# A change to a kernel

A Trainium2 kernel in raw Bass. Each change is traced through the code before it is run; then its result is given, and at the end why.

## The inputs

From the reference program:

~~~python
kernel_name = 'mk_metaformer_d1_conv_nchw256_r4_e692e5'
~~~

The reference program's inputs, by name, type and shape:

~~~text
x: float32 [16, 64, 32, 32]
L0_conv_w1: float32 [64, 64, 2, 3]
L0_conv_gamma1: float32 [64]
L0_conv_beta1: float32 [64]
L0_conv_mean1: float32 [64]
L0_conv_var1: float32 [64]
L0_conv_w2: float32 [64, 64, 2, 3]
L0_conv_gamma2: float32 [64]
L0_conv_beta2: float32 [64]
L0_conv_mean2: float32 [64]
L0_conv_var2: float32 [64]
L0_ffn_gate_w: float32 [64, 16]
L0_ffn_gate_b: float32 [16]
L0_ffn_w1: float32 [16, 64, 128]
L0_ffn_w2: float32 [16, 64, 128]
L0_ffn_w3: float32 [16, 128, 64]
~~~

## The kernel

This version passes the check below. Parts that the changes do not touch are left out, as marked.

~~~python
from contextlib import ExitStack
import concourse.bass as bass
from concourse import mybir
ALU = mybir.AluOpType
ACT = mybir.ActivationFunctionType
AX = mybir.AxisListType
F32 = mybir.dt.float32
F32R = mybir.dt.float32r
BF16 = mybir.dt.bfloat16
F16 = mybir.dt.float16
U32 = mybir.dt.uint32
I32 = mybir.dt.int32
P = 128
# ... lines 14 to 19 left out
LINES = 20
PER_LINE = 4
def times(a, b):
    if a == 0 or b == 0:
        return 0
    return (0, 1, 2, 3)[1 + (a - 1 + b - 1) % 3]
def expert_on(line, place):
# ... lines 27 to 33 stand in the diff
    B, C, H, W = x.shape
    E, D, HID = ffn_w1.shape
    _, _, KH, KW = w1.shape
    HW = H * W
    PAIRS = B // 2
    CW = 512
    CH = HW // CW
    ROWS = CW // W
    TPC = CW // P
    TILES = 2 * CH * TPC
    TOKENS = B * HW
    PAGES = TOKENS // P + LINES - 1
    BY = 4
    GROUPS = -(-PAGES // BY)
    STRIDE = 2 * D
    PAYLOADS = 4
    LOADS = 8
# ... lines 51 to 57 left out
    pages = nc.dram_tensor("pages", [GROUPS * BY * P, ROW], F32, kind="Internal").ap()
    results = nc.dram_tensor("results", [TOKENS, D], F32, kind="Internal").ap()
    with ExitStack() as ctx:
        def sb(name, shape, dt):
            return ctx.enter_context(nc.sbuf_tensor(name, shape, dt))
        def bank(name, cols=CW):
            return ctx.enter_context(nc.psum_tensor(name, [P, cols], F32))
        def sem(name):
            return ctx.enter_context(nc.semaphore(name))
# ... lines 67 to 86 left out
        rank_int = sb("rank_int", [P, E], I32)
        place_int = sb("place_int", [P, 1], I32)
        place_bits = sb("place_bits", [P, 8], I32)
        place = sb("place", [P, 8], F32)
        counted = sb("counted", [P, 8], I32)
        counted_f = sb("counted_f", [P, 8], F32)
# ... lines 93 to 99 stand in the diff
        up_w = sb("up_w", [P, E, 2, HID], F32R)
        down_raw = sb("down_raw", [P, E, D], F32)
        down_w = sb("down_w", [P, E, STRIDE], F16)
        blank = up_w[:, :, :, :].rearrange("p e m h -> p (e m h)").bitcast(F32)[:, 0:37 * ROW]
        blank = blank.rearrange("p (r w) -> p r w", w=ROW)
# ... lines 105 to 108 left out
        scales = sb("scales", [P, 2], F32)
# ... lines 110 to 117 left out
        rstd = sb("rstd", [P, 2, TILES], F32)
# ... lines 119 to 134 left out
        chosen = sb("chosen", [P, TILES, E], BF16)
        by_x = sb("by_x", [P, TILES, PER_LINE], F32)
        sided = sb("sided", [P, TILES, PER_LINE], F32)
        chosen_t = sb("chosen_t", [P, 2, P], BF16)
# ... lines 139 to 147 stand in the diff
        payload = [sb(f"payload{i}", [P, TILES, ROW], F32) for i in range(PAYLOADS)]
        filled_int = sb("filled_int", [P, LINES], I32)
        left_int = sb("left_int", [P, LINES], I32)
        left_b = sb("left_b", [P, LINES], BF16)
# ... lines 152 to 158 stand in the diff
        back = sb("back", [P, LINES], F32)
        base_old = sb("base_old", [P, LINES], F32)
        page_in = [sb(f"page_in{i}", [P, BY, D + ROW], F32) for i in range(LOADS)]
        xs_hi = [sb(f"xs_hi{i}", [P, CW], F32R) for i in range(2)]
# ... lines 163 to 174 left out
        turn = [bank(f"turn{i}") for i in range(2)]
# ... lines 176 to 182 left out
        count_ps = lines[:, 0:TILES * LINES].rearrange("p (t l) -> p t l", l=LINES)
        rank_ps = lines[:, 0:(TILES + 1) * LINES].rearrange("p (t l) -> p t l", l=LINES)
        table_link = sem("table_link")
        bn_in, gate_in, conv_in, down_in = sem("bn_in"), sem("gate_in"), sem("conv_in"), sem("down_in")
        up_in = [sem(f"up_in{m}") for m in range(2)]
        x_loaded = [sem(f"x_loaded{i}") for i in range(2)]
        blanked = sem("blanked")
# ... lines 190 to 196 stand in the diff
        guessed = [sem(f"guessed{n}") for n in range(2)]
        refined = [sem(f"refined{n}") for n in range(2)]
        weights_placed = sem("weights_placed")
        widened, norm_ready, x_ln_ready = sem("widened"), sem("norm_ready"), sem("x_ln_ready")
        conv1_ready, relu1_ready, conv1_read = sem("conv1_ready"), sem("relu1_ready"), sem("conv1_read")
        conv2_ready, conv2_read, relu_ready, x2_ready = sem("conv2_ready"), sem("conv2_read"), sem("relu_ready"), sem("x2_ready")
        centered2, squared2, copied2 = sem("centered2"), sem("squared2"), sem("copied2")
        var2_ready, var2_read, rstd2_ready = sem("var2_ready"), sem("var2_read"), sem("rstd2_ready")
        turned_ready, channels_ready = sem("turned_ready"), sem("channels_ready")
        gate_ready, gate_read, route_link = sem("gate_ready"), sem("gate_read"), sem("route_link")
        gap_ready, gap_done = sem("gap_ready"), sem("gap_done")
        chosen_ready, chosen_turned, chosen_read = sem("chosen_ready"), sem("chosen_turned"), sem("chosen_read")
        counts_ready, hot_ready, ranks_ready, slots_ready = sem("counts_ready"), sem("hot_ready"), sem("ranks_ready"), sem("slots_ready")
        scattered = [sem(f"scattered{i}") for i in range(PAYLOADS)]
        page_loaded = [sem(f"page_loaded{i}") for i in range(LOADS)]
        rows_turned, xs_hi_ready, xs_ready = sem("rows_turned"), sem("xs_hi_ready"), sem("xs_ready")
        up_ready, silu_done, hidden_done = sem("up_ready"), sem("silu_done"), sem("hidden_done")
        scaled_done = sem("scaled_done")
        hidden_turned, hi_done, lo_done = sem("hidden_turned"), sem("hi_done"), sem("lo_done")
        down_done, low_read, result_ready = sem("down_done"), sem("low_read"), sem("result_ready")
        returned = [sem(f"returned{i}") for i in range(LOADS)]
        result_loaded = [sem(f"result_loaded{q}") for q in range(PAIRS)]
# ... lines 219 to 227 stand in the diff
        def pages_of(g):
            return min(BY, PAGES - BY * g)
        def groups_of_pair(q):
            return -(-(TILES * (q + 1) + LINES - 1) // BY)
        EARLY = PAIRS - 2
        back_step = {TILES * q + 54 + 2 * c: (q, c) for q in range(EARLY) for c in range(CH)}
        last_down = {BY * g + pages_of(g) + LAG: g for g in range(GROUPS)}
        @block.sync
        def _(sp):
# ... lines 237 to 241 left out
            sp.dma_start(conv_raw[0:C, :], w1.rearrange("o c i j -> o (c i j)")).then_inc(conv_in, 16)
            sp.dma_start(conv_raw[C:P, :], w2.rearrange("o c i j -> o (c i j)")).then_inc(conv_in, 16)
            for i, v in enumerate((gamma1, beta1, mean1, var1, gamma2, beta2, mean2, var2)):
                sp.dma_start(bn_rows[i:i + 1, :], v.rearrange("(one c) -> one c", one=1)).then_inc(bn_in, 16)
            sp.wait_ge(pool_made, PM_GATE)
            for half in range(2):
                sp.dma_start(gate_mat[half * D:(half + 1) * D, half, :], gate_w).then_inc(gate_in, 16)
# ... lines 249 to 254 left out
            sp.dma_start(down_raw[:, :, :], ffn_w3.rearrange("e h d -> h e d")).then_inc(down_in, 16)
# ... lines 256 to 268 left out
            for g in range(GROUPS):
# ... lines 270 to 272 left out
                rows = pages[g * BY * P:(g * BY + n) * P, :].rearrange("(n p) w -> p n w", p=P)
# ... lines 274 to 290 left out
            for c in range(CH):
                half = slice(c * TILES // 2, (c + 1) * TILES // 2)
                sp.dma_start(result_in[(PAIRS - 1) % 2][:, half, :], result_rows(PAIRS - 1)[:, half, :])\
                    .then_inc(last_loaded[c], 16)
            for i in range(OUTS):
                sp.wait_ge(stored[i], sum(16 if q < EARLY else 16 * CH for q in range(i, PAIRS, OUTS)))
        @block.gpsimd
        def _(pool):
            pool.memset(ident[:, :], 0.0).then_inc(pool_made, 1)
            pool.memset(mean_mat[:, :], 0.0).then_inc(pool_made, 1)
            pool.wait_ge(pool_made, 2)
            pool.affine_select(out=ident[:, :], in_=ident[:, :], compare_op=ALU.not_equal, fill=1.0,
                               base=0, pattern=[[-1, P]], channel_multiplier=1).then_inc(pool_made, 1)
            for half in range(2):
                pool.wait_ge(pool_made, PM_IDENT + half)
                pool.memset(mean_mat[half * C:(half + 1) * C, half * C:(half + 1) * C], 1.0 / C)\
                    .then_inc(pool_made, 1)
            pool.wait_ge(pool_made, 5)
            pool.memset(mean_col[:, :], 0.0).then_inc(pool_made, 1)
            pool.memset(minus_half[:, :], -0.5).then_inc(pool_made, 1)
            pool.wait_ge(pool_made, 7)
            pool.memset(mean_col[0:C, 0:1], 1.0 / C).then_inc(pool_made, 1)
            pool.wait_ge(pool_made, 8)
            pool.memset(mean_col[C:P, 1:2], 1.0 / C).then_inc(pool_made, 1)
            pool.wait_ge(pool_made, 9)
            pool.memset(gate_mat[:, :, :], 0.0).then_inc(pool_made, 1)
            pool.iota(rank_int[:, :], [[-1, E]], base=E, channel_multiplier=0).then_inc(pool_made, 1)
            pool.wait_ge(pool_made, PM_GATE)
            pool.iota(place_int[:, :], [[0, 1]], base=0, channel_multiplier=1).then_inc(pool_made, 1)
            pool.iota(counted[:, :], [[1, 8]], base=0, channel_multiplier=0).then_inc(pool_made, 1)
            pool.iota(token_int[:, :], [[1, TILES]], base=0, channel_multiplier=TILES).then_inc(pool_made, 1)
            pool.memset(upper[:, :], 1.0).then_inc(pool_made, 1)
# ... lines 323 to 336 stand in the diff
                        out=pages, out_offset=bass.IndirectOffsetOnAxis(ap=slot_int[q % PAYLOADS][:, t:t + 1], axis=0),
                        in_=payload[q % PAYLOADS][:, t, :], in_offset=None)\
                        .then_inc(scattered[q % PAYLOADS], 16)
            for q in range(PAIRS):
                scatter(q)
            for n in range(PAGES):
# ... lines 343 to 345 left out
                pool.indirect_dma_start(
# ... lines 347 to 349 left out
                    bounds_check=TOKENS - 1, oob_is_err=False).then_inc(returned[g % LOADS], 16)
        @block.scalar
        def _(act):
            act.preload_act_table_set("natural_log_exp_and_others")
            act.wait_ge(dve_made, 1)
            act.activation(warm[:, 1:2], warm[:, 0:1], ACT.Copy).then_inc(signed, 1)
# ... lines 356 to 380 left out
            def root(n, q):
# ... lines 382 to 388 left out
                act.activation(guess[:, n, :], log_var[:, n, :], ACT.Exp, scale=-0.5).then_inc(guessed[n], 1)
            def wide(c, q):
# ... lines 391 to 393 left out
                half = TILES // 2
                act.activation(rstd_wide[:, c * half:(c + 1) * half, :],
                               rstd[:, 0, c * half:(c + 1) * half].unsqueeze(2).to_broadcast([P, half, C]), ACT.Copy)\
                    .then_inc(widened, 1)
# ... lines 398 to 415 left out
                    if q == PAIRS - 1:
                        act.wait_ge(var2_ready, q)
                act.activation(sq[:, cols(c)], cen[c], ACT.Square).then_inc(squared2, 1)
            def copy2(c, q):
# ... lines 420 to 425 stand in the diff
                    act.wait_ge(weights_placed, q)
                act.activation(gap_tanh[:, :], gap[:, :], ACT.Tanh, scale=0.5).then_inc(gap_done, 1)
            def chosen_copy(q):
                act.wait_ge(chosen_turned, q + 1)
                if q:
                    act.wait_ge(counts_ready, q)
                act.activation(chosen_t[:, :, :].rearrange("p a n -> p (a n)"), chosen_ps, ACT.Square)\
                    .then_inc(chosen_read, 1)
            def make_hi(m):
                if m == 0:
# ... lines 436 to 446 stand in the diff
                if 0 <= b < PAIRS:
                    for c in range(CH):
                        square2(c, b)
# ... lines 450 to 458 left out
                if a < PAIRS:
                    for c in range(CH):
                        sign(c, a)
                    for c in range(CH):
# ... lines 463 to 468 stand in the diff
                    for c in range(CH):
                        relu(c, s)
                if a < PAIRS:
# ... lines 472 to 478 left out
            def rows_high(g):
                act.wait_ge(rows_turned, g + 1)
                if g >= 2:
                    act.wait_ge(up_ready, BY * (g - 1))
                width = pages_of(g) * P
                act.activation(xs_hi[g % 2][:, 0:width], small[:, 0:width], ACT.Copy).then_inc(xs_hi_ready, 1)
            def silu(n):
# ... lines 486 to 492 left out
                for j in range(SCALED):
                    last = act.activation(scaled[n % 2][:, j * HID:(j + 1) * HID],
                                          up[n % 2][:, (2 * j + 1) * HID:(2 * j + 2) * HID], ACT.Copy,
                                          scale=page_in[g % LOADS][:, k, D + AT_WEIGHT + j:D + AT_WEIGHT + j + 1])
                last.then_inc(scaled_done, 1)
# ... lines 498 to 524 left out
        def _(pe):
            def transpose_taps():
                pe.wait_ge(taps_signed, 2)
                turned_taps = turn[0][:, :].bitcast(BF16)
                for t in range(len(TAPS)):
                    last = pe.transpose(turned_taps[:, t * P:(t + 1) * P],
# ... lines 531 to 536 left out
            def center(c, q):
# ... lines 538 to 543 left out
                for half in range(2):
                    at = slice(c * CW + half * CW // 2, c * CW + (half + 1) * CW // 2)
                    last = pe.matmul(cen[c][:, half * CW // 2:(half + 1) * CW // 2], center_mat[:, :],
                                     x_in[q % 2][:, at], start=True, stop=True)
                last.then_inc(centered, 1)
            def center2(c, q):
# ... lines 550 to 553 left out
                for half in range(2):
                    at = slice(c * CW + half * CW // 2, c * CW + (half + 1) * CW // 2)
                    last = pe.matmul(cen[c][:, half * CW // 2:(half + 1) * CW // 2], center_mat[:, :],
                                     x2[:, q, at], start=True, stop=True)
                last.then_inc(centered2, 1)
            def conv(which, c, q):
# ... lines 560 to 567 left out
                for t, (i, j) in enumerate(TAPS):
                    last = pe.matmul(cv[c], conv_w[:, which, t, :],
# ... lines 570 to 572 left out
            def variance(n, q):
# ... lines 574 to 582 left out
                for j in range(TILES // 2):
                    last = pe.matmul(var_ps[n][:, 2 * j:2 * j + 2], sq[:, j * P:(j + 1) * P], mean_col[:, :],
                                     start=True, stop=True)
                last.then_inc((var_ready, var2_ready)[n], 1)
            def norm(c, q):
# ... lines 588 to 592 left out
                for t in range(TPC):
                    j = c * TPC + t
                    last = pe.transpose(turn[c][:, t * P:(t + 1) * P],
                                        rstd_wide[:, 2 * j:2 * j + 2, :].rearrange("p a c -> p (a c)"), ident[:, :])
                last.then_inc(norm_ready, 1)
            def turn_channels(c, q):
# ... lines 599 to 602 left out
                for t in range(TPC):
                    j = c * TPC + t
                    last = pe.transpose(turn[c][:, t * P:(t + 1) * P], xc2[:, j * P:(j + 1) * P], ident[:, :])
                last.then_inc(turned_ready, 1)
            def gate(q):
                pe.wait_ge(var2_read, q + 1)
                for j in range(TILES // 2):
                    last = pe.matmul(gate_ps[:, j * 2 * E:(j + 1) * 2 * E], xc2[:, j * P:(j + 1) * P],
                                     gate_mat[:, :, :].rearrange("p a e -> p (a e)"), start=True, stop=True)
                last.then_inc(gate_ready, 1)
            def turn_chosen(q):
# ... lines 614 to 616 left out
                for half in range(2):
                    last = pe.transpose(chosen_ps[:, half * P:(half + 1) * P],
# ... lines 619 to 621 left out
            def count(q):
                pe.wait_ge(chosen_read, q + 1)
                for half in range(2):
                    last = pe.matmul(lines[:, half * 8 * LINES:(half + 1) * 8 * LINES], chosen_t[:, half, :],
                                     incident[:, :, :].rearrange("p t l -> p (t l)"), start=True, stop=True)
                last.then_inc(counts_ready, 1)
            def rank(q):
# ... lines 629 to 632 left out
                for s in range(1, TILES + 1):
                    last = pe.matmul(rank_ps[:, s:TILES + 1, :], ones_b[:, :], line_hot[:, 0:TILES + 1 - s, :],
# ... lines 635 to 637 left out
            for t in range(PAIRS + 3):
# ... lines 639 to 666 left out
                if a < PAIRS:
                    if a == 0:
                        pe.wait_ge(pool_made, PM_GATE)
                        pe.wait_ge(dve_made, DM_TWICE + 1)
                        pe.wait_ge(weights_made, 1)
# ... lines 672 to 681 left out
            def turn_rows(g):
                pe.wait_ge(page_loaded[g % LOADS], 32 * (g // LOADS + 1))
                if g:
                    pe.wait_ge(xs_ready, g)
                for k in range(pages_of(g)):
# ... lines 687 to 697 stand in the diff
                if k == 0:
                    pe.wait_ge(xs_ready, g + 1)
                if n >= 2:
                    pe.wait_ge(hidden_done, n - 1)
                weights = up_w[:, :, :, :].rearrange("p e m h -> p (e m h)")
                for j, e in enumerate(experts):
# ... lines 704 to 706 left out
                    last = pe.matmul(target, xs_lo[g % 2][:, k * P:(k + 1) * P], weights[:, bass.ds(e * 2, 2 * HID)],
                                     start=False, stop=True)
                last.then_inc(up_ready, 1)
            def turn_hidden(n):
# ... lines 711 to 717 left out
                for j in range(PER_LINE):
                    last = pe.transpose(turn[n % 2][:, j * P:(j + 1) * P], hidden[n % 3][:, j * P:(j + 1) * P],
                                        ident[:, :])
                last.then_inc(hidden_turned, 1)
            def down_product(n, experts):
# ... lines 723 to 728 left out
                at = k * 2 * D
                for j, e in enumerate(experts):
                    pe.matmul(lines[:, at:at + 2 * D], hidden_hi[n % 3][:, j * P:(j + 1) * P],
                              weights[:, bass.ds(e, 2 * D)], start=(j == 0), stop=False, skip_group_check=True)
                    last = pe.matmul(lines[:, at:at + D], hidden_lo[n % 3][:, j * P:(j + 1) * P],
                                     weights[:, bass.ds(e, D)], start=False, stop=(j == PER_LINE - 1),
                                     skip_group_check=True)
                last.then_inc(down_done, 1)
            def turn_back(c, q, target):
                pe.wait_ge(result_loaded[q] if q < PAIRS - 1 else last_loaded[c], 16)
                for t in range(TPC):
                    j = c * TPC + t
                    last = pe.transpose(target[:, t * P:(t + 1) * P],
                                        result_in[q % 2][:, 2 * j:2 * j + 2, :].rearrange("p a d -> p (a d)"),
                                        ident[:, :])
                last.then_inc(back_ready, 1)
            pe.wait_ge(weights_made, WM_LARGEST)
            pe.wait_ge(channels_ready, CH * PAIRS)
            pe.transpose(turn[0][0:3, 0:P], largest[:, :], ident[:, :]).then_inc(reduced, 1)
# ... lines 748 to 753 stand in the diff
                if n < PAGES:
                    up_product(n, experts[n])
                if n % BY == 1 and n // BY + 1 < GROUPS:
                    turn_rows(n // BY + 1)
# ... lines 758 to 771 left out
        def _(dve):
# ... lines 773 to 775 left out
            dve.memset(blank[:, :, AT_TOKEN:AT_TOKEN + 1].bitcast(I32), NOWHERE).then_inc(tables_made, 1)
            dve.wait_ge(pool_made, PM_MEAN - 1)
            dve.tensor_copy(ident_b[:, :], ident[:, :]).then_inc(dve_made, 1)
            dve.tensor_tensor(center_mat[:, :], ident[:, :], mean_mat[:, :], ALU.subtract).then_inc(dve_made, 1)
# ... lines 780 to 783 left out
            dve.wait_ge(pool_made, PM_GATE)
            dve.tensor_copy(first_rank[:, :], rank_int[:, :]).then_inc(dve_made, 1)
            raw = bn_raw[:, :].rearrange("p (k v) -> p k v", k=2)
            def batch_norms(part):
# ... lines 788 to 792 left out
                if part == 1:
                    dve.wait_ge(bn_turned, 1)
                    dve.tensor_copy(bn_raw[:, :], turn[1][:, 0:8]).then_inc(dve_made, 1)
                    dve.wait_ge(dve_made, DM_TWICE + 1)
                    dve.tensor_scalar(bn_tmp[:, :, 0:1], raw[:, :, 3:4], EPS_BN, None, ALU.add).then_inc(dve_made, 1)
                    return
                dve.wait_ge(pool_made, PM_BN)
                dve.tensor_tensor(bn[:, :, 0:1], bn_tmp[:, :, 0:1], raw[:, :, 0:1], ALU.mult).then_inc(dve_made, 1)
                dve.wait_ge(dve_made, DM_EPS + 1)
                dve.tensor_tensor(bn_tmp[:, :, 1:2], raw[:, :, 2:3], bn[:, :, 0:1], ALU.mult).then_inc(dve_made, 1)
                dve.wait_ge(dve_made, DM_EPS + 2)
                dve.tensor_tensor(bn[:, :, 1:2], raw[:, :, 1:2], bn_tmp[:, :, 1:2], ALU.subtract).then_inc(dve_made, 1)
                dve.wait_ge(dve_made, DM_ALL)
            def place_taps():
# ... lines 807 to 810 left out
                for half in range(2):
                    rows = slice(half * C, (half + 1) * C)
                    for k in range(2):
                        last = dve.tensor_copy(conv_w[rows, k, :, rows], turned_taps[rows, :, k, :])
                last.then_inc(weights_made, 1)
            def make_tables():
                dve.wait_ge(pool_made, PM_TABLES)
                dve.tensor_copy(upper_b[:, :], upper[:, :])
                dve.memset(ones_b[:, :], 1.0)
                dve.memset(line_hot[:, TILES:TILES + 1, :], 0.0)
# ... lines 821 to 831 stand in the diff
                    .then_inc(tables_made, 1)
                dve.tensor_scalar(place_bits[:, 5:6], place_int[:, :], 4, None, ALU.logical_shift_right)\
                    .then_inc(tables_made, 1)
                dve.wait_ge(tables_made, 6)
# ... lines 836 to 839 left out
                dve.tensor_scalar(place[:, 2:3], place[:, 4:5], 3.0, None, ALU.is_equal).then_inc(tables_made, 1)
                dve.wait_ge(tables_made, 8)
                dve.tensor_reduce(place[:, 3:4], place[:, 0:3], AX.X, ALU.add).then_inc(tables_made, 1)
# ... lines 843 to 845 left out
            def more_tables():
                link = table_link
                y, one, two = place_bits[:, 0:1], place_bits[:, 4:5], place_bits[:, 6:7]
# ... lines 849 to 851 left out
                dve.tensor_tensor(place_bits[:, 3:4], place_bits[:, 2:3], one, ALU.bitwise_xor).then_inc(link, 1)
# ... lines 853 to 860 left out
                dve.tensor_tensor(on_tile[:, :], place[:, 5:6].to_broadcast([P, 8]), counted_f[:, :],
                                  ALU.is_equal).then_inc(link, 1)
# ... lines 863 to 866 left out
            def find_largest(m):
# ... lines 868 to 873 left out
                dve.tensor_reduce(largest[:, m:m + 1], source, AX.X, ALU.max, apply_absolute_value=True)\
                    .then_inc(weights_made, 1)
            def scale_weights():
                def then(ins, count):
                    ins.then_inc(weights_made, 1)
                    dve.wait_ge(weights_made, count)
                dve.wait_ge(reduced, 1)
                dve.tensor_reduce(largest_of[:, :], turn[0][0:3, 0:P], AX.X, ALU.max).then_inc(spread_ready, 1)
                dve.wait_ge(spread_ready, 1)
                dve.tensor_scalar(largest_on[:, :], ident[0:3, 0:3], largest_of[:, 0:1], None, ALU.mult)\
                    .then_inc(spread_ready, 1)
                dve.wait_ge(reduced, 2)
                then(dve.tensor_scalar(largest[:, :], turn[1][:, 0:3], LEAST_WEIGHT, None, ALU.max), 5)
                then(dve.tensor_tensor(largest[:, 1:2], largest[:, 0:1], largest[:, 1:2], ALU.mult), 6)
                then(dve.reciprocal(scales[:, :], largest[:, 1:3]), 7)
                then(dve.tensor_scalar(scales[:, 0:1], scales[:, 0:1], 2.0 ** 14 / D ** 2, None, ALU.mult), 8)
                then(dve.tensor_scalar(scales[:, 1:2], scales[:, 1:2], 2.0 ** 14, None, ALU.mult), 9)
                then(dve.tensor_scalar(scales[:, :].bitcast(U32), scales[:, :].bitcast(U32), EXPONENT_BITS, None,
# ... lines 892 to 910 stand in the diff
                links += 1
                ins.then_inc(route_link, 1)
            def settled(back=0):
                dve.wait_ge(route_link, links - back)
            def spread(a, n):
                return a.unsqueeze(2).to_broadcast([P, TILES, n])
            def x_norm(c, q):
                dve.wait_ge(norm_ready, CH * q + c + 1)
                dve.wait_ge(copied, CH * q + c + 1)
                dve.tensor_tensor(x_ln[:, cols(c)], turn[c][:, :], xc[:, cols(c)], ALU.mult).then_inc(x_ln_ready, 1)
            def conv2(c, q):
                dve.wait_ge(conv2_ready, CH * q + c + 1)
                dve.wait_ge(x_ln_ready, CH * q + c + 1)
                dve.scalar_tensor_tensor(out=bn_sum[:, cols(c)], in0=cv[c], scalar=bn[:, 1, 0:1],
                                         in1=x_ln[:, cols(c)], op0=ALU.mult, op1=ALU.add).then_inc(conv2_read, 1)
            def residual(c, q):
                dve.wait_ge(relu_ready, CH * q + c + 1)
                dve.tensor_tensor(x2[:, q, cols(c)], x_in[q % 2][:, cols(c)], bn_sum[:, cols(c)], ALU.add)\
# ... lines 929 to 936 stand in the diff
                dve.wait_ge(refined[n], q + 1)
                dve.scalar_tensor_tensor(out=slack[:, n, :], in0=var_ps[n], scalar=eps, in1=slack[:, n, :],
                                         op0=ALU.add, op1=ALU.mult).then_inc((var_read, var2_read)[n], 1)
# ... lines 940 to 955 stand in the diff
                then(dve.tensor_reduce(best[:, n, :], logits[:, :, :], AX.X, ALU.max))
                if n == 1:
                    settled()
                    dve.tensor_tensor(gap[:, :], best[:, 0, :], best[:, 1, :], ALU.subtract).then_inc(gap_ready, 1)
                settled()
                then(dve.tensor_tensor(match[:, :, :], logits[:, :, :], spread(best[:, n, :], E), ALU.is_equal))
                settled()
                then(dve.tensor_tensor(key[:, :, :], match[:, :, :], ranks(), ALU.mult))
                settled()
                then(dve.tensor_reduce(best[:, 2 + n, :], key[:, :, :], AX.X, ALU.max))
                settled()
                then(dve.tensor_tensor(pick[:, :, :], key[:, :, :], spread(best[:, 2 + n, :], E), ALU.is_equal))
# ... lines 968 to 973 stand in the diff
                then(dve.tensor_tensor(logits[:, :, :], logits[:, :, :],
                                       gate_bias[:, :].unsqueeze(1).to_broadcast([P, TILES, E]), ALU.add))
            def first_choice():
                settled()
# ... lines 978 to 980 left out
            def second_choice(q):
# ... lines 982 to 985 left out
                dve.tensor_tensor(chosen[:, :, :], pick1[:, :, :], pick2[:, :, :], ALU.subtract).then_inc(chosen_ready, 1)
# ... lines 987 to 991 left out
            def find_line(q):
                dve.wait_ge(counts_ready, q + 1)
                if q:
                    dve.wait_ge(ranks_ready, q)
                dve.tensor_scalar(line_hot[:, 0:TILES, :], count_ps, 1.5, None, ALU.is_ge).then_inc(hot_ready, 1)
            def line_parts(q):
# ... lines 998 to 1022 stand in the diff
                                  by_x[:, :, :], ALU.mult).then_inc(weights_placed, 1)
            def paging(q):
                total = rank_ps[:, TILES, :]
# ... lines 1026 to 1030 left out
                settled()
                then(dve.tensor_tensor(full[:, :], filled_int[:, :], left_int[:, :], ALU.subtract))
                then(dve.tensor_scalar(now[:, :], left_int[:, :], 0.0, None, ALU.is_gt))
                settled()
                then(dve.tensor_tensor(added[:, :], now[:, :], was[:, :], ALU.subtract))
                settled()
# ... lines 1037 to 1050 stand in the diff
                settled()
                then(dve.scalar_tensor_tensor(out=base_old[:, :], in0=filled_int[:, :], scalar=float(P),
                                              in1=back[:, :], op0=ALU.is_lt, op1=ALU.mult))
                settled()
                then(dve.tensor_tensor(base_old[:, :], base_old[:, :], offset[:, :], ALU.add))
                settled()
                then(dve.tensor_tensor(base[:, :], base_old[:, :], full[:, :], ALU.add))
            def slots(q):
# ... lines 1059 to 1068 left out
                then(dve.tensor_tensor(rank_old[:, :, :], rank_old[:, :, :], line_hot[:, 0:TILES, :], ALU.mult))
                settled()
                then(dve.tensor_reduce(slot[:, :], rank_old[:, :, :], AX.X, ALU.add))
                then(dve.tensor_copy(left_b[:, :], left_int[:, :]))
                settled(1)
                if q >= PAYLOADS:
# ... lines 1075 to 1080 stand in the diff
            batch_norms(2)
            make_tables()
            more_tables()
            for t in range(PAIRS + 4):
# ... lines 1085 to 1089 left out
                if 0 <= r < PAIRS:
                    first_choice()
                if 0 <= b < PAIRS:
                    newton(1, b)
# ... lines 1094 to 1101 stand in the diff
                if 0 <= s < PAIRS:
                    for c in range(CH):
                        conv2(c, s)
                    for c in range(CH):
                        residual(c, s)
                if a < PAIRS:
                    newton(0, a)
                if 0 <= r < PAIRS:
                    find_line(r)
                    line_parts(r)
# ... lines 1112 to 1117 stand in the diff
            for m in range(3):
                make_low(m)
            def rows_low(g):
                width = pages_of(g) * P
                dve.wait_ge(xs_hi_ready, g + 1)
                dve.tensor_tensor(xs_lo[g % 2][:, 0:width], small[:, 0:width], xs_hi[g % 2][:, 0:width].bitcast(F32),
                                  ALU.subtract).then_inc(xs_ready, 1)
            def hide(n):
# ... lines 1126 to 1130 left out
                for j in range(SCALED, PER_LINE):
                    at = slice(j * HID, (j + 1) * HID)
# ... lines 1133 to 1137 left out
                dve.tensor_tensor(hidden[n % 3][:, 0:SCALED * HID], scaled[n % 2][:, 0:SCALED * HID],
                                  act_s[n % 2][:, 0:SCALED * HID], ALU.mult).then_inc(hidden_done, 1)
# ... lines 1140 to 1143 left out
            def add_halves(g):
                n = pages_of(g)
                dve.wait_ge(low_read, g + 1)
                if g >= LOADS:
                    dve.wait_ge(returned[g % LOADS], 16 * BY * (g // LOADS))
# ... lines 1149 to 1192 left out
~~~

## The check

Each version is built for the chip and then run in the instruction-level simulator with its race detector on. The run must end, and the outputs must be finite and agree with the reference within bounds. A version can fail by a data race, a semaphore race, a deadlock, NaN or inf, wrong values, a read of memory that it has not written, or a refusal by the build. The simulator fills memory that was never written with NaN and refuses most reads of bytes that still belong to an earlier tile.

## Change 1, to the kernel above

~~~diff
--- before.py
+++ after.py
@@ -27,7 +27,7 @@
     if line >= 16:
         return 4 * (line - 16) + place
     return 4 * place + (times(line // 4, place) ^ (line % 4))
-AT_OFFSET, AT_WEIGHT, AT_TOKEN, ROW = 64, 68, 72, 76
+AT_WEIGHT, AT_TOKEN, ROW = 64, 68, 72
 NOWHERE = 1 << 20
 def metaformer_kernel(nc, x, w1, gamma1, beta1, mean1, var1, w2, gamma2, beta2, mean2, var2,
                       gate_w, gate_b, ffn_w1, ffn_w2, ffn_w3, out):
@@ -93,7 +93,11 @@
         on_line = sb("on_line", [P, LINES], F32)
         on_tile = sb("on_tile", [P, 8], F32)
         incident = sb("incident", [P, 8, LINES], BF16)
-        codes = sb("codes", [P, LINES], F32)
+        expert_of = sb("expert_of", [P, PER_LINE, LINES], F32)
+        line_int = sb("line_int", [P, LINES], I32)
+        line_number = sb("line_number", [P, LINES], F32)
+        page_row_int = sb("page_row_int", [P, 2], I32)
+        page_row = sb("page_row", [P, 2], F32)
         token_int = sb("token_int", [P, TILES], I32)
         both_eps = sb("both_eps", [P, 2], F32)
         up_raw = sb("up_raw", [P, 2, E, HID], F32)
@@ -139,9 +143,6 @@
         by_y = sb("by_y", [P, TILES, PER_LINE], F32)
         line_hot = sb("line_hot", [P, TILES + 1, LINES], BF16)
         upright = sb("upright", [P, TILES], F32)
-        coded = sb("coded", [P, TILES, LINES], F32)
-        code = sb("code", [P, TILES], F32)
-        code_int = sb("code_int", [P, TILES], I32)
         rank_old = sb("rank_old", [P, TILES, LINES], F32)
         slot = sb("slot", [P, TILES], F32)
         slot_int = [sb(f"slot_int{i}", [P, TILES], U32) for i in range(PAYLOADS)]
@@ -152,7 +153,15 @@
         full = sb("full", [P, LINES], F32)
         begun = [sb(f"begun{i}", [P, LINES], F32) for i in range(2)]
         added = sb("added", [P, LINES], F32)
-        summed = sb("summed", [P, 1 + LINES], F32)
+        opened = sb("opened", [P, PAIRS, 1 + LINES], F32)
+        reached = sb("reached", [P, 2, PAIRS * (1 + LINES)], F32)
+        total_reached = sb("total_reached", [P, 2], F32)
+        pairs_behind = sb("pairs_behind", [P, 2], F32)
+        line_of = sb("line_of", [P, 2], F32)
+        on_page = sb("on_page", [P, 2, LINES], F32)
+        expert_on_page = sb("expert_on_page", [P, 2, PER_LINE, LINES], F32)
+        roster_f = sb("roster_f", [P, 2, PER_LINE], F32)
+        roster = sb("roster", [P, 2, PER_LINE], I32)
         all_one = sb("all_one", [P, LINES], F32)
         offset = sb("offset", [P, LINES], F32)
         base = sb("base", [P, LINES], F32)
@@ -190,7 +199,7 @@
         pool_made, dve_made, tables_made = sem("pool_made"), sem("dve_made"), sem("tables_made")
         taps_signed, taps_turned, bn_turned = sem("taps_signed"), sem("taps_turned"), sem("bn_turned")
         weights_made, hi_made, lo_made, reduced = sem("weights_made"), sem("hi_made"), sem("lo_made"), sem("reduced")
-        spread_ready = sem("spread_ready")
+        spread_ready, roster_made, experts_set = sem("spread_ready"), sem("roster_made"), sem("experts_set")
         centered, signed, squared, copied = sem("centered"), sem("signed"), sem("squared"), sem("copied")
         var_ready, var_read, rstd_ready = sem("var_ready"), sem("var_read"), sem("rstd_ready")
         log_made = [sem(f"log_made{n}") for n in range(2)]
@@ -219,9 +228,9 @@
         last_loaded = [sem(f"last_loaded{c}") for c in range(CH)]
         back_ready, back_read = sem("back_ready"), sem("back_read")
         stored = [sem(f"stored{i}") for i in range(OUTS)]
-        PM_IDENT, PM_MEAN, PM_GATE, PM_TABLES, PM_BN = 3, 8, 11, 36, 37
+        PM_IDENT, PM_MEAN, PM_GATE, PM_TABLES, PM_BN = 3, 8, 11, 18, 19
         DM_CENTER, DM_ZEROS, DM_TWICE, DM_EPS, DM_ALL = 5, 8, 10, 12, 15
-        WM_LARGEST, WM_SCALED, WM_ALL = 4, 13, 14
+        WM_LARGEST, WM_SCALES = 4, 10
         block = ctx.enter_context(nc.Block())
         def cols(c):
             return slice(c * CW, (c + 1) * CW)
@@ -323,14 +332,17 @@
             pool.wait_ge(pool_made, 15)
             pool.affine_select(out=upper[:, :], in_=upper[:, :], compare_op=ALU.is_gt, fill=0.0,
                                base=0, pattern=[[1, P]], channel_multiplier=-1).then_inc(pool_made, 1)
-            for l in range(LINES):
-                number = sum(expert_on(l, j) << (4 * j) for j in range(PER_LINE))
-                pool.memset(codes[:, l:l + 1], float(number)).then_inc(pool_made, 1)
+            pool.iota(line_int[:, :], [[1, LINES]], base=1, channel_multiplier=0).then_inc(pool_made, 1)
+            pool.iota(page_row_int[:, :], [[P * P, 2]], base=0, channel_multiplier=P).then_inc(pool_made, 1)
             pool.wait_ge(dve_made, DM_EPS)
             pool.tensor_tensor(bn_tmp[:, :, 0:1], bn_tmp[:, :, 0:1],
                                minus_half[:, 0:2].unsqueeze(2), ALU.pow).then_inc(pool_made, 1)
+            for j in range(PER_LINE):
+                for l in range(LINES):
+                    pool.memset(expert_of[:, j, l:l + 1], float(expert_on(l, j) * STRIDE)).then_inc(experts_set, 1)
             pool.wait_ge(blanked, 64)
             def scatter(q):
+                pool.wait_ge(channels_ready, CH * (q + 1))
                 pool.wait_ge(slots_ready, q + 1)
                 for t in range(TILES):
                     pool.indirect_dma_start(
@@ -420,6 +432,16 @@
                 if q and c == 0:
                     act.wait_ge(gate_ready, q)
                 act.activation(xc2[:, cols(c)], cen[c], ACT.Copy).then_inc(copied2, 1)
+            def channels(c, q):
+                act.wait_ge(turned_ready, CH * q + c + 1)
+                act.wait_ge(rstd2_ready, q + 1)
+                if c == 0 and q >= PAYLOADS:
+                    act.wait_ge(scattered[q % PAYLOADS], 16 * TILES * (q // PAYLOADS))
+                for j in range(TILES // 2):
+                    t = c * TILES // 2 + j
+                    last = act.activation(payload[q % PAYLOADS][:, t, 0:C], turn[c][:, j * C:(j + 1) * C], ACT.Copy,
+                                          scale=rstd[:, 1, t:t + 1])
+                last.then_inc(channels_ready, 1)
             def gap_tangent(q):
                 act.wait_ge(gap_ready, q + 1)
                 if q:
@@ -436,11 +458,15 @@
                     act.wait_ge(blanked, 64)
                     act.wait_ge(up_in[0], 32)
                 else:
-                    act.wait_ge(weights_made, WM_SCALED)
-                if m < 2:
-                    act.activation(up_w[:, :, m, :], up_raw[:, m, :, :], ACT.Copy).then_inc(hi_made, 1)
+                    act.wait_ge(weights_made, WM_SCALES)
+                if m == 0:
+                    act.activation(up_w[:, :, 0, :], up_raw[:, 0, :, :], ACT.Copy).then_inc(hi_made, 1)
+                elif m == 1:
+                    act.activation(up_w[:, :, 1, :], up_raw[:, 1, :, :], ACT.Copy, scale=scales[:, 0:1])\
+                        .then_inc(hi_made, 1)
                 else:
-                    act.activation(down_w[:, :, 0:D], down_raw[:, :, :], ACT.Copy).then_inc(hi_made, 1)
+                    act.activation(down_w[:, :, 0:D], down_raw[:, :, :], ACT.Copy, scale=scales[:, 1:2])\
+                        .then_inc(hi_made, 1)
             act.wait_ge(dve_made, DM_ZEROS)
             for t in range(PAIRS + 3):
                 a, s, b, r = t, t - 1, t - 2, t - 3
@@ -463,6 +489,9 @@
                         square(c, a)
                     for c in range(CH):
                         copy(c, a)
+                if 0 <= b < PAIRS:
+                    for c in range(CH):
+                        channels(c, b)
                 if r >= 0:
                     chosen_copy(r)
                 if 0 <= s < PAIRS:
@@ -687,11 +716,10 @@
                     last = pe.transpose(small[:, k * P:(k + 1) * P], page_in[g % LOADS][:, k, 0:2 * D], ident[:, :])
                 last.then_inc(rows_turned, 1)
             def experts_of(n):
-                g, k = n // BY, n % BY
                 _, values = nc.values_load_multi_w_load_instructions(
-                    page_in[g % LOADS][0:1, k, D + AT_OFFSET:D + AT_OFFSET + PER_LINE].bitcast(I32),
+                    roster[n % P:n % P + 1, n // P, :],
                     engines=[mybir.EngineType.PE], min_val=0, max_val=(E - 1) * STRIDE,
-                    skip_runtime_bounds_check_because="every row's offsets are masked to an expert's number when made")
+                    skip_runtime_bounds_check_because="the offsets are sums of one of a line's experts and zeros")
                 return values
             def up_product(n, experts):
                 g, k = n // BY, n % BY
@@ -748,6 +776,7 @@
             pe.wait_ge(spread_ready, 2)
             pe.matmul(turn[1][:, 0:3], three_ones[:, :], largest_on[:, :], start=True, stop=True).then_inc(reduced, 1)
             pe.wait_ge(lo_made, 3)
+            pe.wait_ge(roster_made, 8)
             turn_rows(0)
             experts = {0: experts_of(0)}
             for n in range(PAGES + LAG):
@@ -821,11 +850,15 @@
                 dve.memset(left_b[:, :], 0.0)
                 dve.memset(begun[0][:, :], 0.0)
                 dve.memset(base[:, :], 0.0)
-                dve.memset(summed[:, :], 0.0)
+                dve.memset(opened[:, :, :], 0.0)
+                dve.tensor_copy(line_number[:, :], line_int[:, :])
+                dve.tensor_copy(page_row[:, :], page_row_int[:, :])
                 dve.memset(all_one[:, :], 1.0)
                 dve.memset(three_ones[:, :], 1.0)
                 for i in range(PAYLOADS):
-                    dve.memset(payload[i][:, :, AT_TOKEN:ROW], 0.0)
+                    dve.memset(payload[i][:, :, AT_TOKEN + 1:ROW], 0.0)
+                    dve.tensor_scalar(payload[i][:, :, AT_TOKEN:AT_TOKEN + 1].bitcast(I32), token_int[:, :].unsqueeze(2),
+                                      i * TILES * P, None, ALU.add)
                 dve.tensor_copy(counted_f[:, :], counted[:, :]).then_inc(tables_made, 1)
                 dve.tensor_scalar(place_bits[:, 0:1], place_int[:, :], 3, None, ALU.bitwise_and).then_inc(tables_made, 1)
                 dve.tensor_scalar(place_bits[:, 4:5], place_int[:, :], 2, 3, ALU.logical_shift_right, ALU.bitwise_and)\
@@ -892,19 +925,19 @@
                                        ALU.bitwise_and), 10)
                 then(dve.scalar_tensor_tensor(out=unscale[:, 0:1], in0=scales[:, 0:1], scalar=2.0, in1=scales[:, 1:2],
                                               op0=ALU.mult, op1=ALU.mult), 11)
-                dve.tensor_scalar(down_raw[:, :, :], down_raw[:, :, :], scales[:, 1:2], None, ALU.mult)\
-                    .then_inc(weights_made, 1)
-                dve.tensor_scalar(up_raw[:, 1, :, :], up_raw[:, 1, :, :], scales[:, 0:1], None, ALU.mult)\
-                    .then_inc(weights_made, 1)
                 dve.reciprocal(unscale[:, 1:2], unscale[:, 0:1]).then_inc(weights_made, 1)
             def make_low(m):
                 dve.wait_ge(hi_made, m + 1)
-                if m < 2:
-                    dve.tensor_tensor(up_w[D:P, :, m, :], up_raw[D:P, m, :, :], up_w[D:P, :, m, :].bitcast(F32),
+                if m == 0:
+                    dve.tensor_tensor(up_w[D:P, :, 0, :], up_raw[D:P, 0, :, :], up_w[D:P, :, 0, :].bitcast(F32),
                                       ALU.subtract).then_inc(lo_made, 1)
+                elif m == 1:
+                    dve.scalar_tensor_tensor(out=up_w[D:P, :, 1, :], in0=up_raw[D:P, 1, :, :], scalar=scales[D:P, 0:1],
+                                             in1=up_w[D:P, :, 1, :].bitcast(F32), op0=ALU.mult, op1=ALU.subtract)\
+                        .then_inc(lo_made, 1)
                 else:
-                    dve.tensor_tensor(down_w[:, :, D:2 * D], down_raw[:, :, :], down_w[:, :, 0:D],
-                                      ALU.subtract).then_inc(lo_made, 1)
+                    dve.scalar_tensor_tensor(out=down_w[:, :, D:2 * D], in0=down_raw[:, :, :], scalar=scales[:, 1:2],
+                                             in1=down_w[:, :, 0:D], op0=ALU.mult, op1=ALU.subtract).then_inc(lo_made, 1)
             links = 0
             def then(ins):
                 nonlocal links
@@ -929,8 +962,8 @@
                     .then_inc(x2_ready, 1)
             def newton(n, q):
                 dve.wait_ge(guessed[n], q + 1)
-                if n == 0 and q:
-                    dve.wait_ge(widened, CH * q)
+                if q:
+                    dve.wait_ge((widened, channels_ready)[n], CH * q)
                 eps = (EPS_CONV_LN, EPS_TOKEN_LN)[n]
                 dve.scalar_tensor_tensor(out=slack[:, n, :], in0=guess[:, n, :], scalar=-0.5, in1=guess[:, n, :],
                                          op0=ALU.mult, op1=ALU.mult).then_inc(refined[n], 1)
@@ -940,16 +973,6 @@
                 dve.wait_ge((var_read, var2_read)[n], q + 1)
                 dve.scalar_tensor_tensor(out=rstd[:, n, :], in0=slack[:, n, :], scalar=1.5, in1=guess[:, n, :],
                                          op0=ALU.add, op1=ALU.mult).then_inc((rstd_ready, rstd2_ready)[n], 1)
-            def channels(c, q):
-                dve.wait_ge(turned_ready, CH * q + c + 1)
-                dve.wait_ge(rstd2_ready, q + 1)
-                if c == 0 and q >= PAYLOADS:
-                    dve.wait_ge(scattered[q % PAYLOADS], 16 * TILES * (q // PAYLOADS))
-                half = slice(c * TILES // 2, (c + 1) * TILES // 2)
-                dve.tensor_tensor(payload[q % PAYLOADS][:, half, 0:C],
-                                  turn[c][:, :].rearrange("p (t d) -> p t d", d=C),
-                                  rstd[:, 1, half].unsqueeze(2).to_broadcast([P, TILES // 2, C]), ALU.mult)\
-                    .then_inc(channels_ready, 1)
             def ranks():
                 return first_rank[:, :].unsqueeze(1).to_broadcast([P, TILES, E])
             def top_one(n, pick):
@@ -968,6 +991,7 @@
                 settled()
             def score(q):
                 dve.wait_ge(gate_ready, q + 1)
+                dve.wait_ge(rstd2_ready, q + 1)
                 dve.tensor_tensor(logits[:, :, :], gate_ps.rearrange("p (t e) -> p t e", e=E),
                                   spread(rstd[:, 1, :], E), ALU.mult).then_inc(gate_read, 1)
                 dve.wait_ge(gate_read, q + 1)
@@ -998,25 +1022,15 @@
                 rows = payload[q % PAYLOADS]
                 dve.wait_ge(hot_ready, q + 1)
                 then(dve.tensor_reduce(upright[:, :], line_hot[:, 0:TILES, 16:LINES], AX.X, ALU.max))
-                then(dve.tensor_tensor(coded[:, :, :], line_hot[:, 0:TILES, :],
-                                       codes[:, :].unsqueeze(1).to_broadcast([P, TILES, LINES]), ALU.mult))
-                settled(1)
+                settled()
                 then(dve.copy_predicated(by_x[:, :, :], spread(upright[:, :].bitcast(U32), PER_LINE), by_y[:, :, :]))
-                settled(1)
-                then(dve.tensor_reduce(code[:, :], coded[:, :, :], AX.X, ALU.add))
-                settled()
-                then(dve.tensor_copy(code_int[:, :], code[:, :]))
-                settled()
-                at = rows[:, :, AT_OFFSET:AT_OFFSET + PER_LINE].bitcast(I32)
-                for j in range(PER_LINE):
-                    shift = 7 - 4 * j
-                    then(dve.tensor_scalar(at[:, :, j], code_int[:, :], abs(shift), 15 * STRIDE,
-                                           ALU.logical_shift_left if shift > 0 else ALU.logical_shift_right,
-                                           ALU.bitwise_and))
-                then(dve.tensor_scalar(rows[:, :, AT_TOKEN:AT_TOKEN + 1].bitcast(I32), token_int[:, :].unsqueeze(2),
-                                       q * TILES * P, None, ALU.add))
+                if q >= PAYLOADS:
+                    dve.wait_ge(scattered[q % PAYLOADS], 16 * TILES * (q // PAYLOADS))
+                    then(dve.tensor_scalar(rows[:, :, AT_TOKEN:AT_TOKEN + 1].bitcast(I32), token_int[:, :].unsqueeze(2),
+                                           q * TILES * P, None, ALU.add))
             def weights(q):
                 dve.wait_ge(gap_done, q + 1)
+                settled()
                 then(dve.tensor_tensor(sided[:, :, :], by_x[:, :, :], spread(gap_tanh[:, :], PER_LINE), ALU.add))
                 settled()
                 dve.tensor_tensor(payload[q % PAYLOADS][:, :, AT_WEIGHT:AT_WEIGHT + PER_LINE], sided[:, :, :],
@@ -1037,14 +1051,17 @@
                 then(dve.scalar_tensor_tensor(out=added[:, :], in0=added[:, :], scalar=float(P), in1=full[:, :],
                                               op0=ALU.mult, op1=ALU.add))
                 settled()
-                then(dve.tensor_tensor_scan(out=summed[:, 1:], data0=all_one[:, :], data1=added[:, :],
-                                            initial=summed[:, 0:1], op0=ALU.mult, op1=ALU.add))
+                then(dve.tensor_tensor_scan(out=opened[:, q, 1:], data0=all_one[:, :], data1=added[:, :],
+                                            initial=opened[:, q, 0:1], op0=ALU.mult, op1=ALU.add))
                 settled()
                 then(dve.scalar_tensor_tensor(out=offset[:, :], in0=was[:, :], scalar=-float(P),
-                                              in1=summed[:, 0:LINES], op0=ALU.mult, op1=ALU.add))
-                settled()
-                then(dve.tensor_copy(summed[:, 0:1], summed[:, LINES:LINES + 1]))
-                settled(1)
+                                              in1=opened[:, q, 0:LINES], op0=ALU.mult, op1=ALU.add))
+                settled()
+                if q + 1 < PAIRS:
+                    then(dve.tensor_copy(opened[:, q + 1, 0:1], opened[:, q, LINES:LINES + 1]))
+                    settled(1)
+                else:
+                    settled()
                 then(dve.tensor_tensor(back[:, :], base[:, :], offset[:, :], ALU.subtract))
                 settled()
                 then(dve.tensor_tensor(back[:, :], back[:, :], was[:, :], ALU.mult))
@@ -1075,6 +1092,30 @@
                     dve.wait_ge(scattered[q % PAYLOADS], 16 * TILES * (q // PAYLOADS))
                 settled()
                 dve.tensor_copy(slot_int[q % PAYLOADS][:, :], slot[:, :]).then_inc(slots_ready, 1)
+            def make_roster():
+                def step(ins, count):
+                    ins.then_inc(roster_made, 1)
+                    dve.wait_ge(roster_made, count)
+                ends = 1 + LINES
+                dve.wait_ge(experts_set, PER_LINE * LINES)
+                settled()
+                step(dve.tensor_tensor(reached[:, :, :], page_row[:, :].unsqueeze(2).to_broadcast([P, 2, PAIRS * ends]),
+                                       opened[:, :, :].rearrange("p q l -> p (q l)").unsqueeze(1)
+                                       .to_broadcast([P, 2, PAIRS * ends]), ALU.is_ge), 1)
+                step(dve.tensor_reduce(total_reached[:, :], reached[:, :, :], AX.X, ALU.add), 2)
+                step(dve.tensor_reduce(pairs_behind[:, :], reached[:, :, :].rearrange("p h (q l) -> p h q l", l=ends)
+                                       [:, :, :, LINES], AX.X, ALU.add), 3)
+                step(dve.scalar_tensor_tensor(out=line_of[:, :], in0=pairs_behind[:, :], scalar=-float(ends),
+                                              in1=total_reached[:, :], op0=ALU.mult, op1=ALU.add), 4)
+                step(dve.tensor_tensor(on_page[:, :, :], line_of[:, :].unsqueeze(2).to_broadcast([P, 2, LINES]),
+                                       line_number[:, :].unsqueeze(1).to_broadcast([P, 2, LINES]), ALU.is_equal), 5)
+                for h in range(2):
+                    last = dve.tensor_tensor(expert_on_page[:, h, :, :],
+                                             on_page[:, h, :].unsqueeze(1).to_broadcast([P, PER_LINE, LINES]),
+                                             expert_of[:, :, :], ALU.mult)
+                step(last, 6)
+                step(dve.tensor_reduce(roster_f[:, :, :], expert_on_page[:, :, :, :], AX.X, ALU.add), 7)
+                step(dve.tensor_copy(roster[:, :, :], roster_f[:, :, :]), 8)
             batch_norms(0)
             place_taps()
             batch_norms(1)
@@ -1094,8 +1135,6 @@
                 if 0 <= r < PAIRS:
                     second_choice(r)
                 if 0 <= b < PAIRS:
-                    for c in range(CH):
-                        channels(c, b)
                     score(b)
                 if 0 <= r < PAIRS:
                     places(r)
@@ -1112,6 +1151,7 @@
                 if a < PAIRS:
                     for c in range(CH):
                         x_norm(c, a)
+            make_roster()
             for m in range(3):
                 find_largest(m)
             scale_weights()
~~~

### Trace

1. Hunks in order.
 - Constants: `AT_OFFSET` goes and `ROW` drops from 76 to 72; this touches `blank`, `pages`, `payload`, `page_in`.
 - SBUF: `codes`, `coded`, `code`, `code_int`, `summed` go; `expert_of`, `line_int`, `page_row`, `opened`, `reached`, `roster` and helpers come.
 - Semaphores `roster_made`, `experts_set` are added; `PM_TABLES`, `PM_BN` become 18, 19; `WM_SCALES = 10` replaces `WM_SCALED` and `WM_ALL`.
 - Pool: two iotas and 80 `expert_of` memsets replace 20 `codes` memsets; `scatter` also waits `channels_ready`.
 - ACT: `channels` arrives from DVE; `make_hi` scales by `scales`.
 - PE: `experts_of` reads `roster` after `roster_made` 8.
 - DVE: `make_tables` fills the tokens; `scale_weights`, `make_low`, `newton`, `score`, `line_parts`, `weights`, `paging` are edited; `make_roster` is new.

2. Shapes first. `blanked` reaches 64 by four DMAs, and `blank` has 37 rows, so the pages buffer would hold 4·37 = 148 pages. `GROUPS*BY = 148` fits `PAGES = 128 + 19 = 147`, hence TOKENS = 16384. That fits PAIRS = 8, TILES = 16, CH = 2. E is 16 and D is 64. `blank` now takes 37·72 = 2664 words of the 4096 in `up_w`, if HID is 128. `page_in` is `D + ROW` = 136 columns, and `[0:2*D]` = 128 stays inside it.

3. `pool_made` count: ident 1, mean_mat 2, select 3, halves 4 and 5, mean_col 6, minus_half 7, columns 8 and 9, gate_mat 10, rank_int 11, place_int 12, counted 13, token_int 14, upper 15, its select 16, line_int 17, page_row_int 18, pow 19. Both constants agree. The 80 memsets count on `experts_set`, which DVE awaits as `PER_LINE * LINES` = 80. They stand ahead of the `blanked` wait and depend on no roster work, so no cycle forms there.

4. `weights_made`: `place_taps` 1, three `find_largest` make 4, then 5 to 9, the exponent mask is 10, `unscale` 11, reciprocal 12. Is `scales` final when ACT reads it? The mask is the last write and carries 10, which is exactly what `make_hi` awaits. `down_raw` and `up_raw` are no longer rewritten in `scale_weights`, so `make_hi` and `make_low` only read them. In `make_low(1)` all operands start at partition 64: `up_raw[D:P]`, `scales[D:P]`, `up_w[D:P]`. The high half is awaited by `hi_made` 2. A masked exponent gives a power of two, so `raw*scale` is the same number as before. Whether an omitted line names `WM_ALL` cannot be seen.

5. Token column. For q < 4, `make_tables` writes `token_int + i*2048` into `payload[i]` after `PM_TABLES`, which covers `token_int` (14). Columns 69 to 71 are zeroed, columns 0 to 63 come from `channels`, 64 to 67 from `weights`. All 72 columns that the scatter reads are written. For q = 4, `line_parts` first waits `scattered[0]` at 16·16·1 = 256, then writes 8192 plus the token number; q = 7 uses `scattered[3]` at 256. The later `weights` write to the same payload stands behind that wait on DVE.

6. Does `scatter` now see both producers? The scatter waits `channels_ready` 2(q+1) for ACT and `slots_ready` q+1 for DVE. ACT overwrites columns 0 to 63 for q = 4 only after `scattered[0]` reaches 256. Scatter 4 cannot supply those increments early, since it needs `channels_ready` 10. That closes both the memory hazard and the semaphore suspicion.

7. `channels` on ACT: c = 0 covers t = 0..7 and c = 1 covers t = 8..15, each reading 64 columns of `turn[c]`, 512 in all. The scale is `rstd[:, 1, t:t+1]`, a per-partition operand, which the Trainium skill's ScalarE page allows; ACT may read PSUM. `rstd2_ready` q+1 orders the read. Could `newton(1, q+1)` overwrite `rstd[:, 1]` while ACT reads? The new `(widened, channels_ready)[n], CH * q` wait covers it: at q+1 it demands every `channels` of earlier pairs. `score` had relied on the removed function for its `rstd2_ready` wait; the diff adds that wait to `score`.

8. Could the move deadlock? In ACT trip t, `channels(t-2)` now precedes `chosen_copy(t-3)` and `relu(t-1)`. It needs `turned_ready` from PE and `newton(1, t-2)` from DVE. On DVE that `newton` stands before `second_choice`, `conv2` and `residual` of the trip. The old DVE stream held `channels` before `conv2`, so nothing PE needed for `turned_ready` rested on `relu` of that trip. What remains is `count(r)`, which awaits `chosen_read`; if PE issued it before `turn_channels(b)` a cycle would form. PE's trip order is left out. In the printed DVE order, `newton(1, b)` comes before `second_choice(r)`, which `turn_chosen` must follow; this does not prove PE order but gives no contrary evidence.

9. `turn[c]` is reused by PE `norm`. The semaphore `channels_ready` keeps its counts and now rises when ACT has read the bank; after the loop PE waits `CH * PAIRS` = 16 before `turn[0]`. The waits in `norm` are left out; a wait on another DVE event may no longer cover ACT.

10. `line_parts` and `weights`: the reduction into `upright` is followed by `settled()` before `copy_predicated`. The latter ends unsettled, and `weights` now has `settled()` before reading `by_x`. `gap_done` still covers the tangent.

11. `paging`: q = 0 scans from the zeroed `opened[:, 0, 0]` into 1..20; the copy then seeds `opened[:, 1, 0]`. `settled(1)` leaves only that copy pending, while `back` reads `offset`, already settled. Later `settled()` calls precede the next scan. At q = 7 no copy is issued, so index 8 is never touched, and the `else` settles.

12. `make_roster` arithmetic. `opened[q, l+1]` is the page row after line l. A page with R in `[opened[q, l], opened[q, l+1])` reaches 21q + l + 1 entries. `pairs_behind` counts pairs whose last entry is reached, namely q. So `line_of` = l + 1, and `line_int` starts at `base=1`. First page R = 0 with line 0 opening it: total 1, line 1, matching. A middle pair q = 3, l = 4 gives 68 − 63 = 5, matching. Past the end: 168 − 8·21 = 0, no match, offset 0, a legal expert. An empty line's equal ends are both reached, so it is skipped. Page 146 is partition 18, column 1: 128·18 + 16384 = 18688 = 146·128.

13. Ordering in `make_roster`: each `step` waits its own count 1 to 8. The two `expert_on_page` products write separate halves, and the wait for 6 follows the second, which DVE's in-order queue finishes after the first. Reduction shapes are [P,2,168], [P,2,8], [P,2,4,20]; values up to 1920 are exact in fp32 and in the int copy. Is `roster` written before PE reads? `pe.wait_ge(roster_made, 8)` stands before `experts_of(0)`, and the buffer is never rewritten.

14. The register load now starts at partitions 0 to 127 rather than 0. It is a four-element I32 row of one partition; the Trainium skill does not say of a restriction for sequencer loads. SBUF: about 3400 bytes come and about 3110 go, net growth of a few hundred bytes.

15. Weighing: no printed line yields a certain fault. The riskiest new access is ACT's read of `turn[c]` and `rstd` with its write to `payload`; `rstd2_ready`, `newton`'s `channels_ready` wait, and the `scatter` wait on `CH * (q + 1)` close the printed hazards. Remaining doubt is PE's unseen order (a deadlock) and `norm`'s unseen wait (a race). The forecast is a pass.

Verdict before the run: it passes the check (chance of passing: 84 in 100).

### Result

The version passed the check. It also gave the right result on a Trainium2 chip.

## Why change 1 passed

A near version failed with a data race:

~~~text
RaceCondition: Single-core race (core 0)
READ(rstd) without proper synchronization with prior op WRITE(rstd) which is DVE instruction #75, but this READ is only synchronized with DVE instructions through #74.
Prior Instruction I-14030 : DVE TensorScalarPtr wait:S[var2_read]>=1 out=[dt.float32@rstd_set+16:[[32, 128], [1, 16]]] in=[dt.float32@slack_set+16:[[32, 128], [1, 16]], 1.5, dt.float32@guess_set+16:[[32, 128], [1, 16]]] op0=AluOpType.add reverse0=False op1=AluOpType.mult reverse1=False apply_transpose=False is_tensor_scalar_addr=False is_scalar_tensor_tensor=True is_tensor_tensor_scan=False negate_second_output=False  update:S[rstd2_ready]++1
[cut]
~~~

From that version to this one:

~~~diff
--- before.py
+++ after.py
@@ -992,4 +992,5 @@
             def score(q):
                 dve.wait_ge(gate_ready, q + 1)
+                dve.wait_ge(rstd2_ready, q + 1)
                 dve.tensor_tensor(logits[:, :, :], gate_ps.rearrange("p (t e) -> p t e", e=E),
                                   spread(rstd[:, 1, :], E), ALU.mult).then_inc(gate_read, 1)
@@ -1030,4 +1031,5 @@
             def weights(q):
                 dve.wait_ge(gap_done, q + 1)
+                settled()
                 then(dve.tensor_tensor(sided[:, :, :], by_x[:, :, :], spread(gap_tanh[:, :], PER_LINE), ALU.add))
                 settled()
~~~

The riskiest spot is `score(q)`. It reads `rstd[:, 1, :]`, which `newton(1, q)` has just written on the same engine. The removed DVE `channels` carried `dve.wait_ge(rstd2_ready, q + 1)` and ran before `score`; its move to ACT took that wait off the DVE queue. `dve.wait_ge(rstd2_ready, q + 1)` in `score` restores it.

The near version lacked that line. It also lacked the `settled()` in `weights`, which stands ahead of `newton(1, b)` in the DVE trip and so cannot order `score`'s read of `rstd`. Its message names prior instruction I-14030, DVE #75: output `rstd_set+16`, the n = 1 half, updating `rstd2_ready`. The READ side is cut off, but the only line of the repair that waits for `rstd2_ready` stands before `score`'s `tensor_tensor`, and ACT `channels` waits `rstd2_ready` itself, so the READ is the one in `score`. "Only synchronized with DVE instructions through #74" fits the code: `gate_ready` follows PE's `pe.wait_ge(var2_read, q + 1)`, so it covers the write that raised `var2_read` (likely #74), not the next write, to `rstd`.

The rule comes from the Trainium skill's Vector engine page: the DRAIN does not make a same-engine read-after-write safe; a semaphore does. The race detector enforces it here. The other new accesses are held too: ACT waits `rstd2_ready`, `newton` waits `channels_ready` before overwriting `rstd`, and the scatter waits `channels_ready`.

The trace in hindsight. Step 7 decided it: it saw that `score` "had relied on the removed function for its `rstd2_ready` wait" and that the change adds the wait there. The near run confirms that point. Step 15 named ACT's accesses as the riskiest, while the near version failed at the read that step 7 had noted in `score`.

Recounted: `pool_made` ends at 19, `scales` is final at `weights_made` 10, the scatter waits come to 256, and page 146 is row 18688. SBUF is 3400 bytes in against 3108 out.

Step 8 (PE order) and step 9 (`norm`'s wait) rested on left-out lines, and step 4 left open a use of `WM_ALL` there. The pass settles these for the simulator. Step 14's load from other partitions is settled by the simulator pass and by the separate right result on the chip.

To carry over. When a function is moved from one engine to another, list each semaphore wait it took away and find later readers on the old engine that relied on it; on DVE, program order alone does not cover a read of a value just written.
